# A change to a kernel

A Trainium2 kernel in raw Bass. Each change is traced through the code before it is run; then its result is given, and at the end why.

## The inputs

From the reference program:

~~~python
kernel_name = 'mk_decoder_postln_d1_seqx_r8_329ef3'
~~~

The reference program's inputs, by name, type and shape:

~~~text
x: float32 [4, 256, 256]
ctx_1024: float32 [4, 256, 128]
L0_attn_Wq: float32 [256, 256]
L0_attn_bq: float32 [256]
L0_attn_Wk: float32 [256, 256]
L0_attn_bk: float32 [256]
L0_attn_Wv: float32 [256, 256]
L0_attn_bv: float32 [256]
L0_attn_Wo: float32 [256, 256]
L0_attn_bo: float32 [256]
L0_attn_Wi: float32 [256, 1]
L0_attn_bi: float32 [1]
L0_xattn_in_proj_w: float32 [256, 128]
L0_xattn_conv_w: float32 [256, 4]
L0_xattn_conv_b: float32 [256]
L0_xattn_x_proj_w: float32 [40, 256]
L0_xattn_dt_proj_w: float32 [256, 8]
L0_xattn_dt_proj_b: float32 [256]
L0_xattn_A_log: float32 [256, 16]
L0_xattn_D: float32 [256]
L0_ffn_router_w: float32 [256, 8]
L0_ffn_router_b: float32 [8]
L0_ffn_expert_w: float32 [8, 256, 256]
L0_ffn_expert_b: float32 [8, 256]
L0_ffn_out_w: float32 [256, 256]
L0_ffn_out_b: float32 [256]
~~~

## The kernel

This version passes the check below. Parts that the changes do not touch are left out, as marked.

~~~python
from contextlib import ExitStack
import numpy as np
import concourse.bass as bass
from concourse import mybir
F32 = mybir.dt.float32
F32R = mybir.dt.float32r
BF16 = mybir.dt.bfloat16
ALU = mybir.AluOpType
ACT = mybir.ActivationFunctionType
AX = mybir.AxisListType
P = 128
B, S, H = 4, 256, 256
DC = 128
TOK = B * S
NT = TOK // P
HC = H // P
NH, HD = 16, 16
HPC = P // HD
TIDX = max(1, int(S * 0.2))
MINTOK = 32
SLOTS = 52
PAIRS = NH // 2
UNUSED = 12
SC = 2 * SLOTS
NS, TAPS, DR = 16, 4, 8
E = 8
HALF = TOK // 2
HT = NT // 2
NPAIR = NS // 2
ITER = 2 * NPAIR
EPS = 1e-5
LAG = 2
MOE0 = NPAIR + LAG + 2
PER_ITER = 2
DIRECT = MOE0
UNITS = HT * E // 2
TURN_AFTER = {17: 2, 20: 3, 22: 4, 25: 5, 29: 6}
PROJ_AFTER = {18: 2, 21: 3, 23: 4, 26: 5, 30: 6}
RESIDUAL_AFTER = {17: 2, 20: 3, 23: 4, 26: 5, 30: 6}
NORM_AFTER = {18: 2, 22: 3, 24: 4, 27: 5, 31: 6}
BIAS = 64
A_INP, A_CW, A_CB, A_XP, A_DTB, A_AL, A_D, A_END = np.cumsum([0, H, 2 * TAPS, 2, 2 * P, 2, 2 * NS, 2]).tolist()
C_ID, C_WI, C_BQ, C_BI, C_M8, C_IOTA, C_TRI, C_VM, C_VD, C_TR8, C_ON2, C_END = np.cumsum(
    [0, P, 2 * P, 2, 1, HPC, SLOTS, 2 * S, 2, 2, E * E, P]).tolist()
def decoder_layer(nc, ctxT, pkA, dtpT, pkC, xT, x, wq, wk, wv, wo, rows, headones, sel, bo, ob, ew, rw, ow, eb, rb, out):
    with ExitStack() as ctx:
        def sb(name, shape, dt=F32):
            return ctx.enter_context(nc.sbuf_tensor(name, shape, dt))
        def psum(name, shape):
            return ctx.enter_context(nc.psum_tensor(name, shape, F32))
        def sem(name):
            return ctx.enter_context(nc.semaphore(name))
        psS = psum("psS", [P, 4, 512])
        psB = psum("psB", [P, 512])
        psA = psum("psA", [P, 3, 512])
# ... lines 56 to 69 left out
        ho_eb = sb("ho_eb", [P, E * H], F32R)
        ho_r = ho_eb[0:NH, 0:NH * SLOTS].rearrange("p (m s) -> p m s", m=HC)
        eb_st = ho_eb[BIAS:P, :]
        s_sel = sb("s_sel", [P, 2 * NS, P], BF16)
# ... lines 74 to 82 left out
        ones2r = sb("ones2r", [P, P], F32R)[BIAS:P, :]
        ident = c[:, C_ID:C_ID + P]
        cwh = sb("cwh", [P, 2 * TAPS + 2])
        aneg = sb("aneg", [P, 2 * NS])
# ... lines 87 to 103 left out
        s_eb = du[BIAS:P, :, :].rearrange("p e t -> p (e t)")
        psm = sb("psm", [P, 2, 512])
        r1 = dtl = psm[:, :, :].rearrange("p e l -> p (e l)")
        impc = sb("impc", [P, NT])
        junk = sb("junk", [P, S])
# ... lines 109 to 117 left out
        QT = sb("QT", [P, HC, TOK])
# ... lines 119 to 121 left out
        Vbd = sb("Vbd", [SC, B * PAIRS, 2, HD + 1])
        mx = sb("mx", [P, NH])
        mTn = sb("mTn", [NH, P], F32R)
        Pm = sb("Pm", [P, PAIRS, SC])
        s_dtpT = Pm[:, 0:3, :].rearrange("p j s -> p (j s)")[:, 0:H]
        s_ho = Pm[0:NH, :, :].rearrange("p (m j) s -> p m (j s)", m=HC)
        PT = sb("PT", [SC, PAIRS, P])
        s_rows = PT[0:1, 0:4, :].rearrange("p (i j) t -> p i (j t)", i=2)
        rden = sb("rden", [P, NH])
        On = junk
        OT = sb("OT", [P, HC, P])
# ... lines 133 to 155 left out
                 "rw", "rb", "ow", "eb"]
        L = {n: sem("ld_" + n) for n in names}
        inproj_mm, xc_ok, th_ok, u_ok, xdbl_mm = sem("inproj_mm"), sem("xc_ok"), sem("th_ok"), sem("u_ok"), sem("xdbl_mm")
        part1_ok, dtl_ok, rest_ok, part2_ok, bc_ok = (sem(n) for n in ("part1_ok", "dtl_ok", "rest_ok", "part2_ok", "bc_ok"))
        dt_mm, spm_ok, spe_ok, spl_ok, delta_ok, du_ok = (sem(n) for n in ("dt_mm", "spm_ok", "spe_ok", "spl_ok", "delta_ok", "du_ok"))
        aexp_ok, aneg_ok, diag_ok, prep_ok = (sem(n) for n in ("aexp_ok", "aneg_ok", "diag_ok", "prep_ok"))
        imp_mm, imp_ok, impc_mm, onehot_ok, qt_mm, qt_ok = (sem(n) for n in ("imp_mm", "imp_ok", "impc_mm", "onehot_ok", "qt_mm", "qt_ok"))
        xsel_mm, xs_ok, kt_mm, v_mm, bdk_ok, vbd_ok, ho_ok = (sem(n) for n in ("xsel_mm", "xs_ok", "kt_mm", "v_mm", "bdk_ok", "vbd_ok", "ho_ok"))
        score_mm, max_ok, mT_mm, mTn_ok, shift_mm, probs_ok, pT_mm, pT_ok, av_mm, on_ok, oT_mm, oT_ok, wo_mm = (
            sem(n) for n in ("score_mm", "max_ok", "mT_mm", "mTn_ok", "shift_mm", "probs_ok", "pT_mm", "pT_ok", "av_mm",
                             "on_ok", "oT_mm", "oT_ok", "wo_mm"))
        xb_ok, y1_ok, mv1_ok, rs1_ok, x1_ok, zt_ok, z_ok = (sem(n) for n in ("xb_ok", "y1_ok", "mv1_ok", "rs1_ok", "x1_ok", "zt_ok", "z_ok"))
        b_mm, bb_ok, c_mm, dA_ok, dBu_ok, scan_ok, prod_ok, sum_mm = (
            sem(n) for n in ("b_mm", "bb_ok", "c_mm", "dA_ok", "dBu_ok", "scan_ok", "prod_ok", "sum_mm"))
        ysum_ok, yg_ok, yT_mm, y2_ok, rs2_ok, x2_ok, x2T_mm, x2h_ok, x2l_ok, x2b_ok = (
            sem(n) for n in ("ysum_ok", "yg_ok", "yT_mm", "y2_ok", "rs2_ok", "x2_ok", "x2T_mm", "x2h_ok", "x2l_ok", "x2b_ok"))
        hi_ok, lo_ok, rt_mm, lg_ok, ls_ok, le_ok, gate_ok = (sem(n) for n in ("hi_ok", "lo_ok", "rt_mm", "lg_ok", "ls_ok", "le_ok", "gate_ok"))
        ex_mm, ge_ok, mix_ok, cT_mm, cT_ok, ow_mm, y3_ok, rs3_ok, fin_ok = (
            sem(n) for n in ("ex_mm", "ge_ok", "mix_ok", "cT_mm", "cT_ok", "ow_mm", "y3_ok", "rs3_ok", "fin_ok"))
        mv2_ok, mv3_ok, ewh_ok, ewl_ok, ebh_ok, ebl_ok, top_ok = (
            sem(n) for n in ("mv2_ok", "mv3_ok", "ewh_ok", "ewl_ok", "ebh_ok", "ebl_ok", "top_ok"))
        lgT_ok, lgt_mm, nm_ok, count_ok = (sem(n) for n in ("lgT_ok", "lgt_mm", "nm_ok", "count_ok"))
        stats_ok, stats2_ok, rden_ok = sem("stats_ok"), sem("stats2_ok"), sem("rden_ok")
        psm_ok = [sem(f"psm{e}_ok") for e in range(2)]
        ew_ld = [sem(f"ld_ew{q}") for q in range(4)]
        dve_step, pool_step, stored = sem("dve_step"), sem("pool_step"), sem("stored")
        X4 = [psS[:, 2 * e:2 * e + 2, :].rearrange("p n (b l) -> p (n b) l", b=2) for e in range(2)]
        yps = [psS[:, e, :] for e in range(2)]
        def turned(t):
            return (psA if t < HT else psS)[:, (t % HT) // 2, (t % 2) * H:(t % 2 + 1) * H]
        def pair_end(t):
            return t - t % 2 + 2
        def router_bank(hb):
            return psA[:, 2, :] if hb == 0 else psS[:, 2, :]
        def expert_bank(i):
            return psA[:, i % 2, :] if i < UNITS else (psS[:, 3, :], psA[:, 0, :], psA[:, 1, :], psS[:, 2, :])[i % 4]
# ... lines 192 to 211 left out
        def _(pe):
            def in_proj(e):
                for n in range(2):
                    mm = pe.matmul(psS[:, 2 * e + n, :], a[:, A_INP + e * P:A_INP + (e + 1) * P],
                                   s_ctxT[:, n * 512:(n + 1) * 512], start=True, stop=True)
                mm.then_inc(inproj_mm, 1)
            def importance(n):
                dst = psB[:, :] if n == 0 else psA[:, 0, :]
                for k in range(HC):
                    mm = pe.matmul(dst, c[:, C_WI + k * P:C_WI + (k + 1) * P], s_xT[:, k, n * 512:(n + 1) * 512],
                                   start=k == 0, stop=k == HC - 1)
                mm.then_inc(imp_mm, 1)
            def queries(i):
                m, n = i // 2, i % 2
                if i >= 2:
                    pe.wait_ge(qt_ok, i - 1)
                if i == 1:
                    pe.wait_ge(imp_ok, 2)
                for k in range(HC):
                    mm = pe.matmul(psA[:, 2 if n == 0 else 0, :], s_wq[:, k, m * P:(m + 1) * P],
                                   s_xT[:, k, n * 512:(n + 1) * 512], start=k == 0, stop=k == HC - 1)
                mm.then_inc(qt_mm, 1)
            def x_proj(e):
                pe.wait_ge(u_ok, e + 1)
                if e == 0:
                    pe.wait_ge(xc_ok, 1)
                for n in range(2):
                    mm = pe.matmul(psS[:, n, :], a[:, A_XP + e * P:A_XP + (e + 1) * P], u[:, e, n * 512:(n + 1) * 512],
                                   start=e == 0, stop=e == 1)
                    if e == 1:
                        mm.then_inc(xdbl_mm, 1)
            def delta_proj(e):
                for n in range(2):
                    bank = 2 + n if e == 0 else n
                    mm = pe.matmul(psS[:, bank, :], s_dtpT[32:32 + DR, e * P:(e + 1) * P],
                                   dtl[32:32 + DR, n * 512:(n + 1) * 512], start=True, stop=True)
                mm.then_inc(dt_mm, 1)
            def bcast_b(k, j):
                hb, n = k // NPAIR, 2 * (k % NPAIR) + j
                if 2 * k + j >= 1:
                    pe.wait_ge(bb_ok, 2 * k + j)
                pe.matmul(psB[:, :], s_sel[:, n, :], stack[:, hb * 512:(hb + 1) * 512],
                          start=True, stop=True).then_inc(b_mm, 1)
            def bcast_c(k):
                hb, p = k // NPAIR, k % NPAIR
                if k >= 1:
                    pe.wait_ge(prod_ok, 2 * k)
                for j in range(2):
                    mm = pe.matmul(psS[:, 2 + j, :], s_sel[:, NS + 2 * p + j, :], stack[:, hb * 512:(hb + 1) * 512],
                                   start=True, stop=True)
                mm.then_inc(c_mm, 1)
            def skip_sum(hb):
                for e in range(2):
                    if hb == 1:
                        pe.wait_ge(ysum_ok, e + 1)
                    pe.matmul(yps[e], diagD[:, e, :], u[:, e, hb * 512:(hb + 1) * 512], start=True, stop=False)
            def state_sum(k, e):
                pe.wait_ge(psm_ok[e], k + 1)
                pe.matmul(yps[e], ident, psm[:, e, :], start=False, stop=k % NPAIR == NPAIR - 1).then_inc(sum_mm, 1)
            def direct_sum(k):
                pe.wait_ge(prod_ok, 2 * k + 1)
                for j in range(2):
                    mm = pe.matmul(yps[0], ident, hs[:, 0, j * 512:(j + 1) * 512], start=False,
                                   stop=k % NPAIR == NPAIR - 1 and j == 1)
                mm.then_inc(sum_mm, 1)
            def scores(un):
                b, t = un // 2, un
                if un >= 1:
                    pe.wait_ge(pT_ok, un)
                for m in range(HC):
                    mm = pe.matmul(psA[:, m, 0:HPC * SLOTS], QT[:, m, t * P:(t + 1) * P],
                                   bdK[:, m * B + b, :, :], start=True, stop=True)
                mm.then_inc(score_mm, 1)
            def max_turn(un):
                pe.wait_ge(max_ok, un + 1)
                if un >= 2:
                    pe.wait_ge(oT_ok, un - 1)
                pe.transpose(psA[0:NH, 2, 0:P], mx[:, :], ident).then_inc(mT_mm, 1)
            def shift(un):
                pe.wait_ge(mTn_ok, un + 1)
                for m in range(HC):
                    mm = pe.matmul(psA[:, m, 0:HPC * SLOTS], mTn[:, :], ho_r[:, m, :], start=False, stop=True,
                                   skip_group_check=True)
                mm.then_inc(shift_mm, 1)
            def probs_turn(un):
                pe.wait_ge(probs_ok, un + 1)
                for j in range(PAIRS):
                    mm = pe.transpose(psA[0:SC, j // 4, (j % 4) * P:(j % 4 + 1) * P], Pm[:, j, :], ident)
                mm.then_inc(pT_mm, 1)
            def mix_values(un):
                pe.wait_ge(pT_ok, un + 1)
                if un >= 1:
                    pe.wait_ge(oT_ok, un)
                    pe.wait_ge(y1_ok, un)
                for j in range(PAIRS):
                    mm = pe.matmul(psA[:, 2, P + 34 * j:P + 34 * (j + 1)], PT[:, j, :],
                                   Vbd[:, (un // 2) * PAIRS + j, :, :], start=True, stop=True)
                mm.then_inc(av_mm, 1)
            def out_turn(un):
                pe.wait_ge(on_ok, un + 1)
                for m in range(HC):
                    mm = pe.transpose(psA[:, 2, m * P:(m + 1) * P], On[:, m * P:(m + 1) * P], ident)
                mm.then_inc(oT_mm, 1)
            def out_proj(un):
                pe.wait_ge(oT_ok, un + 1)
                for m in range(HC):
                    mm = pe.matmul(psA[:, 2, 256:512], OT[:, m, :], s_wo[:, m, :], start=m == 0, stop=m == HC - 1)
                mm.then_inc(wo_mm, 1)
# ... lines 320 to 330 left out
            for t in range(NT):
                mm = pe.transpose(psA[:, 1, t:t + 1], imp[0:1, t * P:(t + 1) * P], ident[0:1, 0:1])
            mm.then_inc(impc_mm, 1)
            queries(1)
# ... lines 335 to 343 left out
            pe.wait_ge(L["sel"], 16)
            bcast_b(0, 0)
            queries(3)
            bcast_b(0, 1)
            bcast_b(1, 0)
            bcast_b(1, 1)
            pe.wait_ge(onehot_ok, 1)
            pe.wait_ge(prep_ok, 1)
            pe.wait_ge(L["x"], 16)
            pe.wait_ge(qt_ok, 4)
            for k in range(HC):
                if k == 1:
                    pe.wait_ge(delta_ok, 1)
                    bcast_c(0)
                for b in range(B):
                    for q in range(2):
# ... lines 360 to 366 left out
            mm.then_inc(xsel_mm, 1)
            bcast_b(2, 0)
            pe.wait_ge(xs_ok, 2)
            pe.wait_ge(L["wk"], 16)
            pe.wait_ge(L["rows"], 16)
            for m in range(HC):
                dst = psA[:, 2, m * B * SLOTS:(m + 1) * B * SLOTS]
                for k in range(HC):
                    pe.matmul(dst, s_wk[:, k, m * P:(m + 1) * P], xs[:, k, :, 0, :], start=k == 0, stop=False)
                mm = pe.matmul(dst, s_rows[0:1, 0, m * P:(m + 1) * P], occ[:, :, 0, :], start=False, stop=True)
            mm.then_inc(kt_mm, 1)
            bcast_c(1)
            bcast_b(2, 1)
            pe.wait_ge(delta_ok, 2)
            pe.wait_ge(diag_ok, 1)
            skip_sum(0)
            pe.wait_ge(L["wv"], 16)
            def values(b):
                dst = psA[0:SC, b // 2, (b % 2) * H:(b % 2 + 1) * H]
                for k in range(HC):
                    pe.matmul(dst, xs[:, k, b, :, :], s_wv[:, k, :], start=k == 0, stop=False)
                pe.matmul(dst, occ[:, b, :, :], s_rows[0:1, 1, :], start=False, stop=True).then_inc(v_mm, 1)
            values(0)
            def y_turns(hb):
                pe.wait_ge(yg_ok, 2 * (hb + 1))
                if hb == 0:
                    pe.wait_ge(pT_ok, NT)
                else:
                    pe.wait_ge(ysum_ok, 4)
                for t in range(hb * HT, (hb + 1) * HT):
                    b, q = t // 2, t % 2
                    for e in range(2):
                        mm = pe.transpose(turned(t)[:, e * P:(e + 1) * P],
                                          yg[:, e, (b % 2) * S + q * P:(b % 2) * S + (q + 1) * P], ident)
                    mm.then_inc(yT_mm, 1)
            def x2_turn(t):
                pe.wait_ge(x2_ok, t + 1)
                pe.wait_ge(y2_ok, pair_end(t))
                for m in range(HC):
                    mm = pe.transpose(turned(t)[:, m * P:(m + 1) * P], x2[:, t, m * P:(m + 1) * P], ident)
                mm.then_inc(x2T_mm, 1)
            def router(hb):
# ... lines 409 to 412 left out
                else:
                    pe.wait_ge(prod_ok, 2 * ITER)
                pe.wait_ge(x2l_ok, HT * (hb + 1))
                i = 0
# ... lines 417 to 422 left out
            def router_turn(hb):
                pe.wait_ge(lgT_ok, hb + 1)
                for t in range(HT):
                    mm = pe.transpose(router_bank(hb)[:, t * E:(t + 1) * E], lgT[:, t * P:(t + 1) * P], ident[0:E, 0:E])
                mm.then_inc(lgt_mm, 1)
            def expert_pair(i):
                t, q = i // (E // 2), i % (E // 2)
                if i == 0:
                    pe.wait_ge(ebl_ok, 1)
                    pe.wait_ge(x2l_ok, HT)
                elif 2 <= i < UNITS:
                    pe.wait_ge(ge_ok, i - 1)
                elif UNITS <= i < UNITS + 4:
                    pe.wait_ge(ge_ok, UNITS)
                    pe.wait_ge(prod_ok, 2 * ITER)
                    if i == UNITS + 3:
                        pe.wait_ge(lg_ok, 2)
                elif i >= UNITS + 4:
                    pe.wait_ge(ge_ok, i - 3)
                cols = slice(q * 512, (q + 1) * 512)
                dst = expert_bank(i)
                pe.matmul(dst, ones2r[:, :], eb_st[:, cols], start=True, stop=False)
                for m in range(HC):
                    pe.matmul(dst, x2h[t // HT][:, t % HT, m, :], ew_hi[:, m, cols], start=False, stop=False)
                    pe.matmul(dst, x2h[t // HT][:, t % HT, m, :], ew_lo[:, m, cols], start=False, stop=False)
                    mm = pe.matmul(dst, x2l[t // HT][:, t % HT, m, :], ew_hi[:, m, cols], start=False, stop=m == HC - 1)
                mm.then_inc(ex_mm, 1)
            def mixed_turn(t):
                pe.wait_ge(mix_ok, E * (t + 1))
                if t == 0:
                    pe.wait_ge(lg_ok, 1)
                if t >= 1:
                    pe.wait_ge(y3_ok, t)
                for m in range(HC):
                    mm = pe.transpose(psA[:, 2, m * P:(m + 1) * P], cmb[:, t % 2, m * P:(m + 1) * P], ident)
                mm.then_inc(cT_mm, 1)
            def mixed_proj(t):
                if t == 0:
                    pe.wait_ge(L["ow"], 16)
                pe.wait_ge(cT_ok, t + 1)
                if t >= 1:
                    pe.wait_ge(y3_ok, t)
                for m in range(HC):
                    mm = pe.matmul(psA[:, 2, H:2 * H], cT[:, m, :], s_ow[:, m, :], start=m == 0, stop=m == HC - 1)
                mm.then_inc(ow_mm, 1)
            for k in range(ITER):
                first, second = k - LAG, k - LAG - 1
                if first >= 2 and first < NT:
                    scores(first)
                if 1 <= k <= DIRECT:
                    state_sum(k - 1, 0)
                if first == 0:
                    pe.wait_ge(bdk_ok, 1)
                    pe.wait_ge(vbd_ok, 1)
                    pe.wait_ge(ho_ok, 1)
                if first in (0, 1):
                    scores(first)
                if 1 <= k < ITER - 2:
                    bcast_b(k + 2, 0)
                if 0 <= first < NT:
                    max_turn(first)
                if k >= 1:
                    state_sum(k - 1, 1)
                if k == 1:
                    values(1)
                if 0 <= first < NT:
                    shift(first)
                if 0 <= second < NT:
                    mix_values(second)
                if k >= MOE0:
                    expert_pair(PER_ITER * (k - MOE0))
                if k >= DIRECT:
                    direct_sum(k)
                if k == MOE0 - 1:
                    for t in range(HT):
                        x2_turn(t)
                if 1 <= k < ITER - 2:
                    bcast_b(k + 2, 1)
                if 0 <= first < NT:
                    probs_turn(first)
                if second == 0:
                    pe.wait_ge(L["wo"], 16)
                if 0 <= second < NT:
                    out_turn(second)
                    out_proj(second)
                if k == NPAIR:
                    skip_sum(1)
                if k == MOE0 - 2:
                    y_turns(0)
                if k == MOE0 + 3:
                    mixed_turn(0)
                if k >= MOE0:
                    expert_pair(PER_ITER * (k - MOE0) + 1)
                if k == 1:
                    values(2)
                if 1 <= k < ITER - 1:
                    bcast_c(k + 1)
                if k == 1:
                    values(3)
                if k == MOE0 + 3:
                    mixed_proj(0)
                if k == MOE0 - 1:
                    router(0)
                    router_turn(0)
            state_sum(ITER - 1, 1)
            expert_pair(8)
            expert_pair(9)
            y_turns(1)
            mixed_turn(1)
            expert_pair(10)
# ... lines 533 to 551 left out
        def _(act):
# ... lines 553 to 555 left out
            def exps(k, e):
                hb, p = k // NPAIR, k % NPAIR
                act.wait_ge(aneg_ok, 1)
                if k >= 1:
                    act.wait_ge(scan_ok, 2 * (k - 1) + e + 1)
                for j in range(2):
                    o = dA[:, e, j, :, 1:]
                    i = delta[:, e, hb * 512:(hb + 1) * 512].rearrange("p (b l) -> p b l", b=2)[:, :, 1:]
                    x_ = act.activation(o, i, ACT.Exp, scale=aneg[:, e * NS + 2 * p + j:e * NS + 2 * p + j + 1])
                x_.then_inc(dA_ok, 1)
            def copy_b(k, j):
                act.wait_ge(b_mm, 2 * k + j + 1)
                if k >= 2:
                    act.wait_ge(dBu_ok, 2 * (k - 1))
                act.copy(Bb[:, k % 2, j * 512:(j + 1) * 512], psB[:, :]).then_inc(bb_ok, 1)
            def weight_high(q):
                act.wait_ge(ew_ld[q], 16)
                act.copy(ew_hi[:, q // 2, (q % 2) * TOK:(q % 2 + 1) * TOK], ew_in[q]).then_inc(ewh_ok, 1)
            def bias_high():
                act.wait_ge(L["eb"], 16)
                act.copy(eb_st[:, :], s_eb).then_inc(ebh_ok, 1)
            def router_high():
                act.wait_ge(L["rw"], 16)
                act.copy(rw_hi[:, :, :], s_rw[:, :, :])
                act.copy(ones2r[:, :], ones2[:, :]).then_inc(hi_ok, 1)
# ... lines 581 to 588 left out
            def copy_q(i):
                m, n = i // 2, i % 2
                act.wait_ge(qt_mm, i + 1)
                act.activation(QT[:, m, n * 512:(n + 1) * 512], psA[:, 2 if n == 0 else 0, :], ACT.Identity,
                               bias=c[:, C_BQ + m:C_BQ + m + 1]).then_inc(qt_ok, 1)
# ... lines 594 to 616 left out
            for e in range(2):
                act.wait_ge(spe_ok, e + 1)
                act.activation(spm[:, e, :], spe[:, e, :], ACT.Ln, bias=onescol[:, 0:1]).then_inc(spl_ok, 1)
            copy_b(0, 0)
            copy_q(3)
            copy_b(0, 1)
            copy_b(1, 0)
            act.wait_ge(L["ho"], 16)
            act.wait_ge(dt_mm, 2)
# ... lines 626 to 630 left out
            exps(0, 1)
            copy_b(1, 1)
            act.wait_ge(xsel_mm, 1)
            act.wait_ge(spl_ok, 2)
            sel_in = psA[:, 1, 0:HC * B * SLOTS].rearrange("p (k b s) -> p k b s", k=HC, s=SLOTS)
            for d in range(2):
                act.copy(xs[:, :, :, d, :], sel_in)
                act.copy(occ[:, :, d, :], psA[0:1, 0, 0:B * SLOTS].rearrange("p (b s) -> p b s", s=SLOTS)).then_inc(xs_ok, 1)
            def block_keys():
                act.wait_ge(kt_mm, 1)
                for h in range(HPC):
                    i = act.activation(bdK[:, :, h, :], psA[:, 2, 0:HC * B * SLOTS].rearrange("p (g s) -> p g s", s=SLOTS),
                                       ACT.Copy, scale=c[:, C_M8 + h:C_M8 + h + 1])
                i.then_inc(bdk_ok, 1)
            def norm1(t):
                act.wait_ge(nm_ok, t + 1)
                act.activation(x1[:, t, :], x1[:, t, :], ACT.Identity, scale=rs1[:, t:t + 1], bias=nm1[:, t:t + 1]
                               ).then_inc(x1_ok, 1)
            def copy_sums(hb):
                for e in range(2):
                    act.wait_ge(sum_mm, 2 * (NPAIR * (hb + 1) - 1) + e + 1)
                    if hb == 1:
                        act.wait_ge(yg_ok, e + 1)
                    act.copy(ysum[:, e, :], yps[e]).then_inc(ysum_ok, 1)
            def gate_tanh(t):
                act.wait_ge(x1_ok, t + 1)
                act.activation(zt[:, t, :], x1[:, t, :], ACT.Tanh, scale=0.5).then_inc(zt_ok, 1)
            def x2_high(t):
                act.wait_ge(x2T_mm, pair_end(t))
                act.copy(x2h[t // HT][:, t % HT, :, :].rearrange("p m t -> p (m t)"), turned(t)).then_inc(x2h_ok, 1)
            def copy_logits(hb):
                if hb == 0:
                    act.wait_ge(L["rb"], 16)
                else:
                    act.wait_ge(lgt_mm, 1)
                act.wait_ge(rt_mm, hb + 1)
                act.activation(lgT, router_bank(hb)[0:E, :], ACT.Identity, bias=s_rb[:, 0:1]).then_inc(lgT_ok, 1)
            def gate_exp(hb):
                act.wait_ge(ls_ok, hb + 1)
                act.activation(le[:, :, :], ls[:, :, :], ACT.Exp).then_inc(le_ok, 1)
            def gelu(i):
                act.wait_ge(ex_mm, i + 1)
                if i >= 4:
                    act.wait_ge(mix_ok, 2 * (i - 3))
                act.activation(ge[:, i % 4, :], expert_bank(i), ACT.Gelu_apprx_tanh).then_inc(ge_ok, 1)
            def copy_mixed(t):
                act.wait_ge(cT_mm, t + 1)
                if t >= 1:
                    act.wait_ge(ow_mm, t)
                act.copy(cT[:, :, :].rearrange("p m t -> p (m t)"), psA[:, 2, 0:H]).then_inc(cT_ok, 1)
            for k in range(ITER):
                first, second = k - LAG, k - LAG - 1
                if k + 1 < ITER:
                    exps(k + 1, 0)
                if 1 <= k < ITER - 2:
                    copy_b(k + 2, 0)
                if k + 1 < ITER:
                    exps(k + 1, 1)
                if k == 0:
                    copy_b(2, 0)
                if k == 1:
                    block_keys()
                if 0 <= first < NT:
                    act.wait_ge(mT_mm, first + 1)
                    if first >= 1:
                        act.wait_ge(shift_mm, first)
                    act.mul(mTn[:, :], psA[0:NH, 2, 0:P], -1.0).then_inc(mTn_ok, 1)
                if k == MOE0:
                    gate_exp(0)
                if k == MOE0 - 1:
                    for t in range(HT):
                        x2_high(t)
                if 0 <= first < NT:
                    act.wait_ge(shift_mm, first + 1)
                    if first >= 1:
                        act.wait_ge(pT_mm, first)
                    act.activation(Pm[:, :, :].rearrange("p (m j) s -> p m (j s)", m=HC), psA[:, 0:2, 0:HPC * SLOTS],
                                   ACT.Exp, scale=float(HD) ** -0.5).then_inc(probs_ok, 1)
                if k == NPAIR:
                    copy_sums(0)
                if k + 2 < ITER:
                    copy_b(k + 2, 1)
                if 0 <= first < NT:
                    act.wait_ge(pT_mm, first + 1)
                    if first >= 1:
                        act.wait_ge(av_mm, first)
                    act.copy(PT[:, :, :].rearrange("p (m j) s -> p m (j s)", m=2), psA[0:SC, 0:2, :]).then_inc(pT_ok, 1)
                if 0 <= second < NT:
                    act.wait_ge(oT_mm, second + 1)
                    if second >= 1:
                        act.wait_ge(wo_mm, second)
                    act.copy(OT[:, :, :].rearrange("p m t -> p (m t)"), psA[:, 2, 0:256]).then_inc(oT_ok, 1)
                if 0 <= k - LAG - 2 < NT:
                    norm1(k - LAG - 2)
                    gate_tanh(k - LAG - 2)
                if k == MOE0 - 1:
                    copy_logits(0)
# ... lines 728 to 754 left out
        def _(dve):
            steps = [0]
            def link(ins):
                steps[0] += 1
                ins.then_inc(dve_step, 1)
                dve.wait_ge(dve_step, steps[0])
            def conv(e):
                dve.wait_ge(inproj_mm, e + 1)
                o = xc[:, e, :].rearrange("p (b l) -> p b l", b=B)
                link(dve.tensor_scalar(o, X4[e], cwh[:, e * TAPS + 3:e * TAPS + 4], cwh[:, 2 * TAPS + e:2 * TAPS + e + 1],
                                       ALU.mult, ALU.add))
                for d in range(1, TAPS):
                    i = dve.scalar_tensor_tensor(o[:, :, d:], X4[e][:, :, :S - d],
                                                 cwh[:, e * TAPS + 3 - d:e * TAPS + 4 - d], o[:, :, d:], ALU.mult, ALU.add)
                    if d < TAPS - 1:
                        link(i)
                i.then_inc(xc_ok, 1)
            def silu(e):
                dve.wait_ge(th_ok, e + 1)
                dve.scalar_tensor_tensor(u[:, e, :], th[:, e, :], 1.0, xc[:, e, :], ALU.add, ALU.mult).then_inc(u_ok, 1)
# ... lines 775 to 787 left out
            def delta_in(e):
                return psS[:, 2 if e == 0 else 0:4 if e == 0 else 2, :].rearrange("p n l -> p (n l)")
# ... lines 790 to 805 left out
            def clamped(e):
                dve.wait_ge(dt_mm, e + 1)
                dve.tensor_scalar(spm[:, e, :], delta_in(e), a[:, A_DTB + e:A_DTB + e + 1], 40.0, ALU.add,
                                  ALU.min).then_inc(spm_ok, 1)
# ... lines 810 to 820 left out
            for e in range(2):
                i = dve.tensor_scalar(diagD[:, e, :], ident, a[:, A_D + e:A_D + e + 1], None, ALU.mult)
            i.then_inc(diag_ok, 1)
            link(dve.tensor_tensor(rank[:, :], gtc[:, :], eqc[:, :], ALU.add))
# ... lines 825 to 838 left out
            def block_values():
                dve.wait_ge(v_mm, B)
                for g in range(2):
                    dve.tensor_tensor(Vbd[:, g * 2 * PAIRS:(g + 1) * 2 * PAIRS, :, 0:HD],
                                      psA[0:SC, g, :].rearrange("p (g h d) -> p g h d", h=2, d=HD),
                                      c[0:SC, C_VM:C_VM + 2].unsqueeze(1).unsqueeze(3).to_broadcast([SC, 2 * PAIRS, 2, HD]),
                                      ALU.mult)
                dve.tensor_copy(Vbd[:, :, :, HD:HD + 1],
                                c[0:SC, C_VD:C_VD + 2].unsqueeze(1).unsqueeze(3).to_broadcast([SC, B * PAIRS, 2, 1])
                                ).then_inc(vbd_ok, 1)
            def scan(k, e):
                dve.wait_ge(dA_ok, 2 * k + e + 1)
                dve.wait_ge(dBu_ok, 2 * k + e + 1)
                if k >= 1 and (e == 1 or k <= DIRECT):
                    dve.wait_ge(psm_ok[e], k)
                if k > DIRECT and e == 0:
                    dve.wait_ge(sum_mm, 2 * k - 1)
                dve.tensor_tensor_scan(hs[:, e, :], dA[:, e, :, :, :].rearrange("p j b l -> p (j b l)"), dBu[:, e, :],
                                       0.0, ALU.mult, ALU.add).then_inc(scan_ok, 1)
            def times_c(k, e):
                dve.wait_ge(c_mm, k + 1)
                dve.wait_ge(scan_ok, 2 * k + e + 1)
                dve.tensor_tensor(hs[:, e, :], hs[:, e, :], cps.rearrange("p n l -> p (n l)"), ALU.mult).then_inc(prod_ok, 1)
            def add_pair(k):
                dve.wait_ge(prod_ok, 2 * k + 1)
                if k >= 1:
                    dve.wait_ge(sum_mm, 2 * (k - 1) + 1)
                dve.tensor_tensor(psm[:, 0, :], hs[:, 0, 0:512], hs[:, 0, 512:1024], ALU.add).then_inc(psm_ok[0], 1)
            def score_max(un):
                dve.wait_ge(score_mm, un + 1)
                if un >= 1:
                    dve.wait_ge(mT_mm, un)
                dve.tensor_reduce(mx[:, :].rearrange("p (m h) -> p m h", m=HC),
                                  psA[:, 0:2, 0:HPC * SLOTS].rearrange("p m (h s) -> p m h s", s=SLOTS), AX.X, ALU.max
                                  ).then_inc(max_ok, 1)
            def attention_sums(un):
                dve.wait_ge(av_mm, un + 1)
                if un >= 1:
                    dve.wait_ge(oT_mm, un)
                if un + 1 < NT:
                    dve.wait_ge(mTn_ok, un + 2)
                o = psA[:, 2, P:P + NH * (HD + 1)].rearrange("p (h d) -> p h d", d=HD + 1)
                dve.reciprocal(rden[:, :].unsqueeze(2), o[:, :, HD:HD + 1]).then_inc(rden_ok, 1)
            def normalise(un):
                dve.wait_ge(rden_ok, un + 1)
                o = psA[:, 2, P:P + NH * (HD + 1)].rearrange("p (h d) -> p h d", d=HD + 1)
                dve.tensor_tensor(On[:, :].rearrange("p (h d) -> p h d", d=HD), o[:, :, 0:HD],
                                  rden[:, :].unsqueeze(2).to_broadcast([P, NH, HD]), ALU.mult).then_inc(on_ok, 1)
            def moments(y, mv, done):
                link(dve.bn_stats(st[:, :], y))
                dve.bn_aggr(mv, st[:, :]).then_inc(done, 1)
            def residual1(t):
                dve.wait_ge(wo_mm, t + 1)
                dve.wait_ge(xb_ok, t + 1)
                dve.tensor_tensor(x1[:, t, :], psA[:, 2, 256:512], xb[:, t, :], ALU.add).then_inc(y1_ok, 1)
            def stats1(t):
                dve.wait_ge(y1_ok, t + 1)
                dve.bn_stats(st[:, :], x1[:, t, :]).then_inc(stats_ok, 1)
            def moments1(t):
                dve.wait_ge(stats_ok, t + 1)
                dve.bn_aggr(mv1[:, t, :], st[:, :]).then_inc(mv1_ok, 1)
            def gate_z(t):
                dve.wait_ge(zt_ok, t + 1)
                dve.scalar_tensor_tensor(zt[:, t, :], zt[:, t, :], 1.0, x1[:, t, :], ALU.add, ALU.mult).then_inc(z_ok, 1)
            def gated(hb, e):
                dve.wait_ge(ysum_ok, 2 * hb + e + 1)
                dve.wait_ge(z_ok, 4 * (hb + 1))
                if hb == 1:
                    dve.wait_ge(yT_mm, HT)
                dve.scalar_tensor_tensor(yg[:, e, :].rearrange("p (b l) -> p b l", b=2),
                                         ysum[:, e, :].rearrange("p (b l) -> p b l", b=2), 0.5,
                                         zt[:, :, :].rearrange("p (b e) l -> p b e l", e=2)[:, 2 * hb:2 * hb + 2, e, :],
                                         ALU.mult, ALU.mult).then_inc(yg_ok, 1)
            def residuals2(hb):
                tiles = range(hb * HT, (hb + 1) * HT)
                for t in tiles:
                    dve.wait_ge(yT_mm, pair_end(t))
                    dve.tensor_tensor(x2[:, t, :], turned(t), x1[:, t, :], ALU.add).then_inc(y2_ok, 1)
                for t in tiles:
                    dve.wait_ge(y2_ok, t + 1)
                    dve.bn_stats(st2[:, t % HT, :], x2[:, t, :]).then_inc(stats2_ok, 1)
                for t in tiles:
                    dve.wait_ge(stats2_ok, t + 1)
                    dve.bn_aggr(mv2[:, t, :], st2[:, t % HT, :]).then_inc(mv2_ok, 1)
            def norm2(t):
                dve.wait_ge(rs2_ok, t + 1)
                dve.tensor_scalar(x2[:, t, :], x2[:, t, :], mv2[:, t, 0:1], rs2[:, t:t + 1], ALU.subtract,
                                  ALU.mult).then_inc(x2_ok, 1)
            def x2_low(t):
                dve.wait_ge(x2h_ok, pair_end(t))
                dve.tensor_tensor(x2l[t // HT][:, t % HT, :, :].rearrange("p m t -> p (m t)"), turned(t),
                                  x2h[t // HT][:, t % HT, :, :].rearrange("p m t -> p (m t)").bitcast(F32), ALU.subtract
                                  ).then_inc(x2l_ok, 1)
# ... lines 932 to 947 left out
            def gate_weights(hb):
                dve.wait_ge(le_ok, hb + 1)
                dve.wait_ge(top_ok, hb + 1)
                link(dve.tensor_tensor(le[:, :, :], le[:, :, :], rk8[:, :, :], ALU.mult))
                link(dve.tensor_reduce(gs[:, :], le[:, :, :], AX.X, ALU.add))
                link(dve.reciprocal(gr[:, :], gs[:, :]))
                link(dve.tensor_tensor(gates[:, hb * HT:(hb + 1) * HT, :], le[:, :, :],
                                       gr[:, :].unsqueeze(2).to_broadcast([P, HT, E]), ALU.mult))
            def mix_part(i, h):
                t, q = i // (E // 2), i % (E // 2)
                o, x_ = cmb[:, t % 2, :], 2 * q + h
                if x_ == 0 and t >= 2:
                    dve.wait_ge(cT_mm, t - 1)
                if h == 0:
# ... lines 962 to 969 left out
            def mix(i):
                mix_part(i, 0)
                mix_part(i, 1)
            def residual3(t):
                dve.wait_ge(ow_mm, t + 1)
                dve.wait_ge(x2b_ok, t // HT + 1)
                dve.tensor_tensor(y3[:, t % 2, :], psA[:, 2, H:2 * H], x2b[:, t, :], ALU.add).then_inc(y3_ok, 1)
                dve.wait_ge(y3_ok, t + 1)
                moments(y3[:, t % 2, :], mv3[:, t, :], mv3_ok)
            def norm3(t):
                dve.wait_ge(rs3_ok, t + 1)
                dve.tensor_scalar(fin[:, t, :], y3[:, t % 2, :], mv3[:, t, 0:1], rs3[:, t:t + 1], ALU.subtract,
                                  ALU.mult).then_inc(fin_ok, 1)
            for k in range(ITER):
                first, second = k - LAG, k - LAG - 1
                scan(k, 0)
                scan(k, 1)
                if 0 <= k - LAG - 2 < NT:
                    residual1(k - LAG - 2)
                if first == 0:
                    block_values()
                if 2 <= first < NT:
                    score_max(first)
                if 0 <= k - LAG - 2 < NT:
                    stats1(k - LAG - 2)
                if k == MOE0 - 1:
                    for t in range(HT):
                        norm2(t)
                times_c(k, 0)
                if 0 <= k - LAG - 2 < NT:
                    moments1(k - LAG - 2)
                if k > MOE0:
                    mix_part(PER_ITER * (k - MOE0 - 1), 0)
                times_c(k, 1)
                if first in (0, 1):
                    score_max(first)
                if k == MOE0:
                    gate_ranks(0)
                if k > MOE0:
                    mix_part(PER_ITER * (k - MOE0 - 1), 1)
                    mix(PER_ITER * (k - MOE0 - 1) + 1)
                if k < DIRECT:
                    add_pair(k)
                if 0 <= second < NT:
                    attention_sums(second)
                if 0 <= k - LAG - 3 < NT:
                    gate_z(k - LAG - 3)
                if 0 <= second < NT:
                    normalise(second)
                if k == NPAIR:
                    gated(0, 0)
                    gated(0, 1)
                if k == MOE0 - 2:
                    residuals2(0)
                if k == MOE0 - 1:
                    for t in range(HT):
                        x2_low(t)
                if k == MOE0:
                    gate_weights(0)
# ... lines 1029 to 1060 left out
        def _(pool):
            steps = [0]
            def link(ins):
                steps[0] += 1
                ins.then_inc(pool_step, 1)
                pool.wait_ge(pool_step, steps[0])
            def rstd(mv, ve, rs, t, done, ready, n=1):
                pool.wait_ge(ready, t + n)
                link(pool.tensor_scalar(ve[:, t:t + n], mv[:, t:t + n, 1], EPS, 1.0, ALU.add, ALU.mult))
                pool.tensor_tensor(rs[:, t:t + n], ve[:, t:t + n], mhalf[:, t:t + n], ALU.pow).then_inc(done, n)
            def add_bias(hb):
                pool.wait_ge(x2_ok, HT * (hb + 1))
                pool.wait_ge(L["ob"], 16)
                pool.tensor_tensor(x2b[:, hb * HT:(hb + 1) * HT, :], x2[:, hb * HT:(hb + 1) * HT, :],
                                   s_ob[:, :].unsqueeze(1).to_broadcast([P, HT, H]), ALU.add).then_inc(x2b_ok, 1)
            def add_pair(k):
                pool.wait_ge(prod_ok, 2 * k + 2)
                if k >= 1:
                    pool.wait_ge(sum_mm, 2 * k)
                pool.tensor_tensor(psm[:, 1, :], hs[:, 1, 0:512], hs[:, 1, 512:1024], ALU.add).then_inc(psm_ok[1], 1)
            for e in range(2):
                pool.memset(dA[:, e, :, :, 0:1], 0.0)
            pool.memset(mhalf[:, :], -0.5)
            pool.memset(onescol[:, :], 1.0).then_inc(prep_ok, 1)
            pool.wait_ge(prep_ok, 1)
            for q in range(4):
                pool.wait_ge(ewh_ok, q + 1)
                part = slice((q % 2) * TOK, (q % 2 + 1) * TOK)
                pool.tensor_tensor(ew_lo[:, q // 2, part], ew_in[q], ew_hi[:, q // 2, part].bitcast(F32),
                                   ALU.subtract).then_inc(ewl_ok, 1)
            pool.wait_ge(ebh_ok, 1)
# ... lines 1092 to 1096 left out
            pool.wait_ge(L["bo"], 16)
            for k in range(ITER):
                hb = k // NPAIR
                for e in range(2):
                    pool.wait_ge(du_ok, e + 1)
                    pool.wait_ge(bb_ok, 2 * k + 2)
                    if k >= 1:
                        pool.wait_ge(scan_ok, 2 * (k - 1) + e + 1)
                    pool.tensor_tensor(dBu[:, e, :].rearrange("p (j l) -> p j l", j=2),
                                       Bb[:, k % 2, :].rearrange("p (j l) -> p j l", j=2),
                                       du[:, e, hb * 512:(hb + 1) * 512].unsqueeze(1).to_broadcast([P, 2, 512]),
                                       ALU.mult).then_inc(dBu_ok, 1)
                    if e == 1 and 0 <= k - LAG - 3 < NT:
                        t = k - LAG - 3
                        rstd(mv1, ve1, rs1, t, rs1_ok, mv1_ok)
                        pool.wait_ge(rs1_ok, t + 1)
# ... lines 1113 to 1121 left out
                if k == MOE0 + 1:
                    add_bias(0)
            add_pair(ITER - 1)
            rstd(mv3, ve3, rs3, 0, rs3_ok, mv3_ok)
            rstd(mv2, ve2, rs2, HT, rs2_ok, mv2_ok, HT)
# ... lines 1127 to 1129 left out
def constants():
# ... lines 1131 to 1140 left out
    ones2[[BIAS, BIAS + 32]] = 1
    headones = np.zeros((NH, HC, HPC, SLOTS), np.float32)
    for h in range(NH):
        headones[h, h // HPC, h % HPC] = 1
    sel = np.zeros((P, 2 * NS, P), np.float32)
    for r in range(2 * NS):
        for first in (0, 64, 96):
            sel[first + r, r] = 1
    return np.eye(P, dtype=np.float32), mask8, iota, tri, own, own * weight[:, None], tri8, ones2, headones.reshape(NH, HC, -1), sel
def chunked(w):
    return np.ascontiguousarray(w.reshape(2, P, -1).transpose(1, 0, 2))
def kernel(**inputs):
# ... lines 1153 to 1156 left out
    at, xa, ff = ({k[len(p):]: v for k, v in g.items() if k.startswith(p)} for p in ("L0_attn_", "L0_xattn_", "L0_ffn_"))
    ident, mask8, iota, tri, own, weight, tri8, ones2, headones, sel = constants()
    x = g["x"].reshape(TOK, H)
    def flat(v):
        return chunked(v).reshape(P, -1)
# ... lines 1162 to 1167 left out
    pkA = np.concatenate([xa["in_proj_w"].T, flat(xa["conv_w"]), flat(xa["conv_b"]), flat(xp.T), flat(xa["dt_proj_b"]),
                          flat(xa["A_log"]), flat(xa["D"])], 1)
    pkC = np.concatenate([ident, np.repeat(chunked(at["Wi"]), P, 2).reshape(P, -1), flat(at["bq"]),
                          np.broadcast_to(at["bi"].reshape(1, 1), (P, 1)), mask8, iota, tri, own, weight, tri8, ones2], 1)
    eb = np.zeros((64, E * H), np.float32)
# ... lines 1173 to 1182 left out
    for name, v in arrays.items():
        v = np.ascontiguousarray(v)
        feed["in_" + name] = v
        args.append(nc.dram_tensor("in_" + name, v.shape, mybir.dt.from_np(v.dtype), kind="ExternalInput").ap())
    out = nc.dram_tensor("out", (B, S, H), F32, kind="ExternalOutput").ap()
# ... lines 1188 to 1191 left out
~~~

## The check

Each version is built for the chip and then run in the instruction-level simulator with its race detector on. The run must end, and the outputs must be finite and agree with the reference within bounds. A version can fail by a data race, a semaphore race, a deadlock, NaN or inf, wrong values, a read of memory that it has not written, or a refusal by the build. The simulator fills memory that was never written with NaN and refuses most reads of bytes that still belong to an earlier tile.

## Change 1, to the kernel above

~~~diff
--- before.py
+++ after.py
@@ -467,24 +467,24 @@
                 mm.then_inc(ow_mm, 1)
             for k in range(ITER):
                 first, second = k - LAG, k - LAG - 1
-                if first >= 2 and first < NT:
-                    scores(first)
-                if 1 <= k <= DIRECT:
-                    state_sum(k - 1, 0)
+                if 1 <= k < ITER - 2:
+                    bcast_b(k + 2, 0)
+                if k >= 1:
+                    state_sum(k - 1, 1)
                 if first == 0:
                     pe.wait_ge(bdk_ok, 1)
                     pe.wait_ge(vbd_ok, 1)
                     pe.wait_ge(ho_ok, 1)
                 if first in (0, 1):
                     scores(first)
-                if 1 <= k < ITER - 2:
-                    bcast_b(k + 2, 0)
                 if 0 <= first < NT:
                     max_turn(first)
-                if k >= 1:
-                    state_sum(k - 1, 1)
+                if 1 <= k <= DIRECT:
+                    state_sum(k - 1, 0)
                 if k == 1:
                     values(1)
+                if 1 <= k < ITER - 2:
+                    bcast_b(k + 2, 1)
                 if 0 <= first < NT:
                     shift(first)
                 if 0 <= second < NT:
@@ -496,14 +496,17 @@
                 if k == MOE0 - 1:
                     for t in range(HT):
                         x2_turn(t)
-                if 1 <= k < ITER - 2:
-                    bcast_b(k + 2, 1)
                 if 0 <= first < NT:
                     probs_turn(first)
                 if second == 0:
                     pe.wait_ge(L["wo"], 16)
                 if 0 <= second < NT:
                     out_turn(second)
+                if first + 1 >= 2 and k + 1 < ITER - 1:
+                    bcast_c(k + 1)
+                if 2 <= first + 1 < NT:
+                    scores(first + 1)
+                if 0 <= second < NT:
                     out_proj(second)
                 if k == NPAIR:
                     skip_sum(1)
@@ -515,7 +518,7 @@
                     expert_pair(PER_ITER * (k - MOE0) + 1)
                 if k == 1:
                     values(2)
-                if 1 <= k < ITER - 1:
+                if 1 <= k < ITER - 1 and not (first + 1 >= 2 and k + 1 < ITER - 1):
                     bcast_c(k + 1)
                 if k == 1:
                     values(3)
@@ -668,6 +671,11 @@
             def gate_exp(hb):
                 act.wait_ge(ls_ok, hb + 1)
                 act.activation(le[:, :, :], ls[:, :, :], ACT.Exp).then_inc(le_ok, 1)
+            def negate_max(un):
+                act.wait_ge(mT_mm, un + 1)
+                if un >= 1:
+                    act.wait_ge(shift_mm, un)
+                act.mul(mTn[:, :], psA[0:NH, 2, 0:P], -1.0).then_inc(mTn_ok, 1)
             def gelu(i):
                 act.wait_ge(ex_mm, i + 1)
                 if i >= 4:
@@ -684,22 +692,23 @@
                     exps(k + 1, 0)
                 if 1 <= k < ITER - 2:
                     copy_b(k + 2, 0)
+                if k == 1:
+                    block_keys()
+                if 0 <= first < NT and first not in (0, 1):
+                    negate_max(first)
                 if k + 1 < ITER:
                     exps(k + 1, 1)
                 if k == 0:
                     copy_b(2, 0)
-                if k == 1:
-                    block_keys()
-                if 0 <= first < NT:
-                    act.wait_ge(mT_mm, first + 1)
-                    if first >= 1:
-                        act.wait_ge(shift_mm, first)
-                    act.mul(mTn[:, :], psA[0:NH, 2, 0:P], -1.0).then_inc(mTn_ok, 1)
+                if first in (0, 1):
+                    negate_max(first)
                 if k == MOE0:
                     gate_exp(0)
                 if k == MOE0 - 1:
                     for t in range(HT):
                         x2_high(t)
+                if k + 2 < ITER:
+                    copy_b(k + 2, 1)
                 if 0 <= first < NT:
                     act.wait_ge(shift_mm, first + 1)
                     if first >= 1:
@@ -708,8 +717,6 @@
                                    ACT.Exp, scale=float(HD) ** -0.5).then_inc(probs_ok, 1)
                 if k == NPAIR:
                     copy_sums(0)
-                if k + 2 < ITER:
-                    copy_b(k + 2, 1)
                 if 0 <= first < NT:
                     act.wait_ge(pT_mm, first + 1)
                     if first >= 1:
@@ -984,12 +991,12 @@
                 first, second = k - LAG, k - LAG - 1
                 scan(k, 0)
                 scan(k, 1)
-                if 0 <= k - LAG - 2 < NT:
-                    residual1(k - LAG - 2)
                 if first == 0:
                     block_values()
                 if 2 <= first < NT:
                     score_max(first)
+                if 0 <= k - LAG - 2 < NT:
+                    residual1(k - LAG - 2)
                 if 0 <= k - LAG - 2 < NT:
                     stats1(k - LAG - 2)
                 if k == MOE0 - 1:
@@ -1010,10 +1017,10 @@
                     mix(PER_ITER * (k - MOE0 - 1) + 1)
                 if k < DIRECT:
                     add_pair(k)
+                if 0 <= k - LAG - 3 < NT:
+                    gate_z(k - LAG - 3)
                 if 0 <= second < NT:
                     attention_sums(second)
-                if 0 <= k - LAG - 3 < NT:
-                    gate_z(k - LAG - 3)
                 if 0 <= second < NT:
                     normalise(second)
                 if k == NPAIR:
~~~

### Trace

1. The hunks in diff order.
 - PE loop head: `scores(first)` for first >= 2 leaves. `bcast_b(k + 2, 0)`, then `state_sum(k - 1, 1)`, now come first, and `state_sum(k - 1, 0)` moves behind `max_turn`. `bcast_b(k + 2, 1)` moves ahead of `shift`. Touched: psB, psS banks 0 and 1 (`yps`), psm halves 0 and 1, `sum_mm`, `b_mm`.
 - PE middle: the old `bcast_b(k + 2, 1)` place is removed. `bcast_c(k + 1)` and `scores(first + 1)` go between `out_turn` and `out_proj`. Touched: psS banks 2 and 3, psA banks 0 and 1, `c_mm`, `score_mm`.
 - PE late `bcast_c(k + 1)` gets a complementary guard.
 - ACT: `negate_max` is a new function, called early for first >= 2 and late for 0 and 1. `block_keys` moves before `exps(k + 1, 1)`.
 - ACT: `copy_b(k + 2, 1)` moves ahead of the probabilities Exp.
 - DVE: `residual1` goes behind `block_values` and `score_max`.
 - DVE: `gate_z` goes ahead of `attention_sums`.

2. Constants: NPAIR = 8, ITER = 16, MOE0 = DIRECT = 12, NT = 8, LAG = 2.

3. `bcast_b`. Before and after, the order on PE is (k+2,0) then (k+2,1), each waiting `bb_ok` >= 2k'+j with k' = k+2. At k = 1 these are (3,0) at 6 and (3,1) at 7. ACT supplies 6 with `copy_b(2, 1)` in its loop 0, and 7 with `copy_b(3, 0)` in its loop 1. The single bank psB is therefore always drained before it is rewritten. The moved `copy_b(k + 2, 1)` keeps its own `b_mm` and `dBu_ok` waits.

4. `bcast_c` guard. The early form runs when k - 1 >= 2 and k + 1 < 15, that is k = 3..13. The late form runs for k = 1, 2, 14. Each of 2..15 is issued once and in order, and `pe.wait_ge(prod_ok, 2 * k)` travels inside the function. Bank reuse is closed by that wait.

5. `scores`. The early form covers first + 1 = 2..7 at k = 3..8, while 0 and 1 stay at k = 2, 3. At k = 3 `scores(1)` is issued, then `scores(2)` waits `pT_ok` >= 2, which ACT raises after copying psA banks 0 and 1 for unit 1. So the overwrite follows the read. Could this wait hang PE? ACT's PT copy of unit 1 needs `pT_mm` 2, from `probs_turn(1)`, which stands earlier on PE in the same trip. The wait can be met.

6. ACT and DVE moves. `negate_max(un)` carries the `mT_mm` and `shift_mm` waits of the removed inline block. `max_turn` needs `max_ok`, which DVE reaches from scores issued one trip earlier for first >= 2. `residual1(k - 4)` waits `wo_mm` k - 3, issued in PE's trip k - 1, and `mix_values(k - 3)` waits `y1_ok` k - 3, which that same residual gives. `gate_z` waits for `zt_ok` of a trip earlier. No cycle appears among the printed lines.

7. Does swapping the two state sums matter? Both end in `.then_inc(sum_mm, 1)` on one shared semaphore, so a count says which half finished only through their order. Before the change, trip k gave count 2k-1 to e = 0 and 2k to e = 1. Now trip k (1..12) gives 2k-1 to `state_sum(k - 1, 1)` and 2k to `state_sum(k - 1, 0)`.

8. The consumers keep the old numbers. DVE `add_pair(k)` has `dve.wait_ge(sum_mm, 2 * (k - 1) + 1)` and then writes `psm[:, 0, :]`. At k = 1 it waits for 1, which the e = 1 matmul now supplies. The e = 0 matmul, which reads `psm[:, 0, :]` for pair 0, is the second increment. So this wait no longer protects the buffer being overwritten.

9. Does another wait close it? `add_pair(1)` also waits `prod_ok` >= 3, from `times_c(1, 0)`. That one needs `c_mm` 2 from `bcast_c(1)`, issued before the PE loop. `scan(1, 0)` waits `psm_ok[0]` >= 1, DVE's own earlier write of that half, not PE's read. The dA and dBu waits lead to `bb_ok` 4, from broadcasts issued before the loop. None passes through `state_sum(0, 0)`.

10. At k = 2 it is sharper. PE does `state_sum(1, 1)` (count 3), `scores(0)`, `max_turn(0)`, then `state_sum(1, 0)`. `max_turn(0)` waits `max_ok` 1, which DVE raises in `score_max(0)`, shortly before `add_pair(2)`. `add_pair(2)` needs `sum_mm` 3, available before `state_sum(1, 0)`. DVE can then write psm half 0 while PE is still on the transpose or reading that half. The engines run independently unless a semaphore joins them, as the Trainium skill's architecture page says, so this write against a read is unordered.

11. The Pool side: `pool.wait_ge(sum_mm, 2 * k)` for half 1 is met only after both sums, so it is merely stricter. Part of Pool's loop is not printed, but no wait seen in `add_pair` is on a semaphore that Pool raises.

12. A second instance: `copy_sums(0)` on ACT at k = 8 waits 15 for e = 0 and then reads `yps[0]`, psS bank 0. Count 15 now comes from `state_sum(7, 1)`, so `state_sum(7, 0)` may still be writing that bank. The Trainium skill's PSUM page names a TensorE write against a ScalarE read on one bank and quadrant a collision. This is later than trip 1.

13. From k = 13 on, `state_sum(k - 1, 0)` is absent. After trip 12 the count is 24 plus `direct_sum(12)`, 25, which matches `scan(13, 0)`'s wait for 2k - 1 = 25.

14. Weighing: no hang was found in the printed lines. Values could be wrong as well, but the unordered psm half 0 write comes first, already at k = 1 with the race detector on. The forecast is a data race between DVE's `add_pair(k)` and PE's `state_sum(k - 1, 0)`.

Verdict before the run: it fails with a data race (chance of passing: 3 in 100).

### Result

The version failed with a data race.

~~~text
RaceCondition: Single-core race (core 0)
WRITE(psm) without proper synchronization with prior op READ(psm) which is PE instruction #80, but this WRITE is only synchronized with PE instructions through #79.
Prior Instruction I-203 :  PE Matmult wait:S[psm0_ok]>=1 out=[dt.float32@psS_set:[[2048, 128], [1, 512]]] in=[dt.float32@psm_set:[[1024, 128], [1, 512]], dt.float32@s_pkC_set:[[1155, 128], [1, 128]]] start_tensor_calc=False stop_tensor_calc=False tile_size=(128, 128) tile_position=(0, 0)  update:S[sum_mm]++1
Current Instruction I-1772 : DVE TensorTensor wait:S[sum_mm]>=1 out=[dt.float32@psm_set:[[1024, 128], [1, 512]]] in=[dt.float32@hs_set:[[2048, 128], [1, 512]], dt.float32@hs_set+512:[[2048, 128], [1, 512]]] op=AluOpType.add  update:S[psm0_ok]++1
~~~

## Trying a fix

Steps 7, 8 and 12 found it: I-1772's wait for sum_mm >= 1 covers PE through #79, not I-203, read #80. Half 0's sum must take the odd count. Reordering the two calls restores that for add_pair and copy_sums(0) together, without new counts; every other move stays.

~~~diff
--- before.py
+++ after.py
@@ -470,6 +470,6 @@
                 if 1 <= k < ITER - 2:
                     bcast_b(k + 2, 0)
-                if k >= 1:
-                    state_sum(k - 1, 1)
+                if 1 <= k <= DIRECT:
+                    state_sum(k - 1, 0)
                 if first == 0:
                     pe.wait_ge(bdk_ok, 1)
@@ -480,6 +480,6 @@
                 if 0 <= first < NT:
                     max_turn(first)
-                if 1 <= k <= DIRECT:
-                    state_sum(k - 1, 0)
+                if k >= 1:
+                    state_sum(k - 1, 1)
                 if k == 1:
                     values(1)
~~~

Trips 1 to 12 give 2k - 1 to half 0 and 2k to half 1, so add_pair(k) follows the read of psm half 0 and copy_sums(0) follows both sums. No wait points forward in the printed lines. The remaining risk is a second fault: max_turn may now run beside residual1 in psA bank 2, on other columns, and left-out lines may depend on the moved broadcasts. A pass is still likelier. Chance of passing: 82 in 100.

The patched version failed with a data race.

~~~text
PsumBankConflict: PSUM bank conflict (core 0): PE WRITE(psA) and the earlier DVE READ(psA) both use PSUM bank 7, partitions 0-31, and nothing orders them: the earlier instruction is DVE instruction #87 and engine PE is only synchronized with DVE instructions through #86. Two engines may not access one 2048-byte PSUM bank within the same 32-partition quadrant at the same time, reads included and whether or not their bytes overlap (here partitions 0-127 on DVE and 0-15 on PE): the bank is one single-ported RAM per partition and the hardware does not arbitrate. On trn2 the NEFF runs to completion and NRT reports TRAINIUM_NC_ERROR_TYPE_PSUM_COLLISION (NRT_EXEC_COMPLETED_WITH_ERR, code 1004), a colliding read can return corrupted data and a colliding Activation or DVE write is mostly dropped; measured for every pairing of a PE write, an Activation read or write and a DVE read or write in one block, clean across quadrants and across banks. Order the two with a semaphore wait, or put them on different banks. (neuron-cc's scheduler fences such pairs, in a pass concourse does not run; Tile se
~~~

### A second try, on top of the first

The psm message is gone; a fault that it hid now shows. PE's write of psA bank 7, partitions 0-15, fits only max_turn's transpose, [0:NH, 2, 0:P]. It trails DVE #87, a read on partitions 0-127, and is ordered only through #86. Trip 4 shows the pair: score_max(2) raises max_ok, then residual1(0) reads psA[:, 2, 256:512] while max_turn(2) may start. Placing residual1 behind score_max set this off; formerly max_ok implied the read. mix_values(un - 1) waits y1_ok >= un - 1, but after max_turn(un). The same wait has to stand before the transpose, for every un >= 2. It also orders ACT's negate_max read, and both moved DVE calls keep their order. The message is cut after "Tile se".

~~~diff
--- before.py
+++ after.py
@@ -287,4 +287,5 @@
                 if un >= 2:
                     pe.wait_ge(oT_ok, un - 1)
+                    pe.wait_ge(y1_ok, un - 1)
                 pe.transpose(psA[0:NH, 2, 0:P], mx[:, :], ident).then_inc(mT_mm, 1)
             def shift(un):
~~~

Residual1(un - 2) gives y1_ok its count un - 1, so the transpose follows the read in units 2 to 7; units 0 and 1 have no such residual. Its wo_mm count comes from PE's previous trip, and the original order already held max_turn behind it, so a deadlock is unlikely. Other printed reads of psA have counts before the next PE write. A further bank conflict hidden behind this one remains possible. Chance of passing: 85 in 100.

The patched version passed the check.

The runs confirm that both reported races are gone and that the check ends without deadlock; the patched version was not run on a chip. The patch cures both faults, but gives up the swap of the two sums and the overlap of `max_turn` with `residual1`. The first try counts "12" among the steps that "found it": `copy_sums(0)` was already ordered through `shift_mm` >= 7. That `residual1(0)` in trip 4 was the reported read is unconfirmed.

## Why change 1 failed

When two instructions of one engine each increment one semaphore by 1, a count names a producer only through issue order. In the passing kernel, half 0's sum was issued first, so the odd count meant that its half had been read.

The second rule comes from the bank message: two engines need an order on one bank and quadrant even when their columns differ. There, `residual1` standing before `score_max` had protected the transpose.

A chip is exposed too: the Trainium skill's architecture page calls unsynced concurrent access to the same memory a real hazard. Whether a given run is corrupted depends on timing and was not run.

The trace in hindsight. Steps 7 and 8 decided the first fault, and step 9 rightly ruled out other ordering. The recount agrees: counts 2k-1 and 2k over trips 1 to 12, then 25 after `direct_sum(12)`.

Step 12 draws a false conclusion. Count 15 does come from `state_sum(7, 1)`, but in the same trip ACT first waits `shift_mm` >= 7 for the probabilities Exp, and PE issues `shift(6)` after `state_sum(7, 0)`. The read of `yps[0]` is therefore ordered behind that write.

Step 6 checked the waits of the moved `residual1` but not the order that its old place gave `max_turn` through `max_ok`, so the trace missed the bank conflict. Steps 6 and 11 rest partly on unprinted lines. The failing version stopped at the race, so its run does not settle the absence of a deadlock; the patched version ran to the end.

To carry over. When two producers that increment one semaphore are swapped in issue order, recompute for every waiter which producer now makes its count, and check that the read or write the waiter relies on belongs to that producer or to an earlier one in that order, or is ordered before the waiter by another wait, as `copy_sums(0)` was. When a call moves behind one that raises a semaphore, check also what that semaphore no longer implies, by PSUM bank and not only by bytes.
